# A change to a kernel

A Trainium2 kernel in raw Bass. Each change is traced through the code before it is run; then its result is given, and at the end why.

## The inputs

From the reference program:

~~~python
kernel_name = 'mk_rec_standalone_d1_rec_r8_e3acd2'
_drawn_inputs = setup_inputs
def setup_inputs(seed: int=0):
    np.random.seed(seed)
    _w = jnp.asarray
    def _rec_inputs():
        import jax
        import jax.numpy as jnp
        _rk = jax.random.key(seed)
        r_x0 = -0.000292821 + 1.00034 * jax.random.normal(jax.random.fold_in(_rk, 1), (512, 32, 64), jnp.float32)
        return r_x0
    r_x0 = _rec_inputs()
    def _L0_rec_setup():
        import jax, jax.numpy as jnp
        import numpy as np
        BATCH, FIELD, EMB = (256, 32, 64)
        LAYER_SIZES = [64, 64, 64]
        OUT_DIM = 1
        FINAL_DIM = sum(LAYER_SIZES)
        def _cin_layer(W, b, xk, x0):
            return jnp.einsum('ohm,bhd,bmd->bod', W, xk, x0) + b[None, :, None]
        key = jax.random.key(seed)
        ks = jax.random.split(key, 10)
        inp = {'x0': jax.random.normal(ks[0], (BATCH, FIELD, EMB), dtype=jnp.float32), 'W1': jax.random.normal(ks[1], (LAYER_SIZES[0], FIELD, FIELD), dtype=jnp.float32) * 0.05, 'b1': jax.random.normal(ks[2], (LAYER_SIZES[0],), dtype=jnp.float32) * 0.05, 'W2': jax.random.normal(ks[3], (LAYER_SIZES[1], LAYER_SIZES[0], FIELD), dtype=jnp.float32) * 0.05, 'b2': jax.random.normal(ks[4], (LAYER_SIZES[1],), dtype=jnp.float32) * 0.05, 'W3': jax.random.normal(ks[5], (LAYER_SIZES[2], LAYER_SIZES[1], FIELD), dtype=jnp.float32) * 0.05, 'b3': jax.random.normal(ks[6], (LAYER_SIZES[2],), dtype=jnp.float32) * 0.05, 'W_out': jax.random.normal(ks[7], (FINAL_DIM, OUT_DIM), dtype=jnp.float32) * 0.05, 'b_out': jax.random.normal(ks[8], (OUT_DIM,), dtype=jnp.float32) * 0.05}
        return inp
    _L0_rec_all = _L0_rec_setup()
    _L0_rec_in = {k: v for k, v in _L0_rec_all.items() if k in ('W1', 'b1', 'W2', 'b2', 'W3', 'b3', 'W_out', 'b_out')}
    del _L0_rec_all
    return {'r_x0': r_x0, 'L0_rec_W1': _L0_rec_in['W1'], 'L0_rec_b1': _L0_rec_in['b1'], 'L0_rec_W2': _L0_rec_in['W2'], 'L0_rec_b2': _L0_rec_in['b2'], 'L0_rec_W3': _L0_rec_in['W3'], 'L0_rec_b3': _L0_rec_in['b3'], 'L0_rec_W_out': _L0_rec_in['W_out'], 'L0_rec_b_out': _L0_rec_in['b_out']}
def setup_inputs(seed=0):
    import zlib
    import numpy as np
    out = dict(_drawn_inputs(seed))
    spreads = {}
    factors = {'L0_rec_b2': 6.441}
    for name, (base, spread) in spreads.items():
        noise = np.random.default_rng([zlib.crc32(name.encode()), seed]).standard_normal(out[name].shape)
        drawn = base * np.exp(spread * noise) if base else spread * noise
        out[name] = jnp.asarray(drawn.astype(out[name].dtype))
    for name, factor in factors.items():
        out[name] = (out[name] * factor).astype(out[name].dtype)
    return out
~~~

## The kernel

This version passes the check below. Parts that the changes do not touch are left out, as marked.

~~~python
from contextlib import ExitStack
import numpy as np
import concourse.bass as bass
from concourse import mybir
F32 = mybir.dt.float32
F32R = mybir.dt.float32r
ALU = mybir.AluOpType
ACT = mybir.ActivationFunctionType
AX_X = mybir.AxisListType.X
P = 128
FIELDS = 32
UNITS = 64
QUADS = P // FIELDS
BASE = 8
CC, DD, AC, AD = range(4)
TILES = 4
BANK = 512
KINDS = 4
MIX, MIX_HALF, EXCESS_C, EXCESS_D = range(4)
# ... lines 20 to 22 left out
def constants():
    row, col = np.arange(P)[:, None], np.arange(P)[None, :]
    is_x, is_square = row < 2 * FIELDS, col >= 2 * FIELDS
    def sums(index, fields, t):
# ... lines 27 to 29 left out
    first = np.where(row < 2 * FIELDS, sums(col, row, CC), sums(col, row, DD))
    rolls = np.concatenate([is_x & sums(col, row, t) for t in (CC, DD)] + [first], 1)
# ... lines 32 to 34 left out
    turns = np.concatenate([mix, *excess], 1)
# ... lines 36 to 39 left out
def build(nc, x, W1, b1, W2, b2, W3, b3, W_out, b_out, turns_in, rolls_in, picks_in, y):
    BATCH, _, EMB = x.shape
    BJ = 16
    COLS = BJ * EMB
    HALVES = COLS // BANK
    GRANULES = BATCH // (QUADS * BJ)
    CHUNKS = GRANULES * QUADS
    MM = FIELDS * FIELDS
    HALF = FIELDS // 2
    WIDE = FIELDS + HALF
    with ExitStack() as ctx:
        def sb(name, shape, dt=F32):
            return ctx.enter_context(nc.sbuf_tensor(name, shape, dt))
        def sem(name):
            return ctx.enter_context(nc.semaphore(name))
        acc = ctx.enter_context(nc.psum_tensor("acc", [P, 4, BANK], F32))
        sums = ctx.enter_context(nc.psum_tensor("sums", [P, 2, HALVES, BANK], F32))
        sb("unused", [P, 480])
        x_all = sb("x_all", [P, GRANULES * COLS])
        x_rep = sb("x_rep", [P, QUADS, COLS])
        parts = sb("parts", [P, 2, KINDS, COLS])
        stack = sb("stack", [P, QUADS, COLS], F32R)
        z = sb("z", [P, 2, 2, COLS])
        z_hi = sb("z_hi", [P, 2, TILES, COLS], F32R)
        z_lo = sb("z_lo", [P, 2, TILES, COLS], F32R)
        uv = sb("uv", [P, 2, COLS])
        w_hi = sb("w_hi", [P, TILES, P], F32R)
        w_lo = sb("w_lo", [P, TILES, P], F32R)
        rolls = sb("rolls", [P, 2, P], F32R)
        low_hi = sb("low_hi", [P, P], F32R)
        low_lo = sb("low_lo", [P, P], F32R)
        uv_sum = sb("uv_sum", [P, QUADS, GRANULES * BJ])
        x_sum = sb("x_sum", [P, GRANULES * BJ])
        turns = sb("turns", [P, 4, P])
        rolls_f = sb("rolls_f", [P, 3 * P])
        picks = sb("picks", [P, QUADS + 1, QUADS])
        cols = sb("cols", [P, 8])
        w3_col = sb("w3_col", [P, 1])
        v_w2 = sb("v_w2", [P, WIDE + 1])
# ... lines 79 to 88 left out
        ROW = 2 * FIELDS
        setup = x_all[:, 3 * COLS:]
        wg = setup[:, 0:WIDE * ROW]
        w3_sb = setup[:, 3 * MM:4 * MM]
        w2_sb = setup[:, 4 * MM:5 * MM]
        w1_sb = z[0:UNITS, 1, 0, 0:MM].rearrange("p (r c) -> p r c", c=FIELDS)
        rows = wg.rearrange("p (r c) -> p r c", c=ROW)
        def pair_weights(base, distances, transposed):
            step = ROW if transposed else 1
            first = base * (ROW + 1) + distances.start * step
            return bass.AP(wg.tensor, wg.offset + first, [list(wg.ap[0]), [step, len(distances)], [ROW + 1, FIELDS]])
        w3_in = [sem(f"w3_in{half}") for half in range(2)]
        w2_in, w1_in = [sem(f"w2_in{half}") for half in range(2)], sem("w1_in")
        w3_col_in, w2_col_in, cols_late_in, rolls_in_sb = sem("w3_col_in"), sem("w2_col_in"), sem("cols_late_in"), sem("rolls_in_sb")
        low_zero, table_in, rolls_ready = sem("low_zero"), sem("table_in"), sem("rolls_ready")
        v_done, v_copied, v_copied_low, v_whole = sem("v_done"), sem("v_copied"), sem("v_copied_low"), sem("v_whole")
        g_done, g_copied, g_copied_low, long_g = sem("g_done"), sem("g_copied"), sem("g_copied_low"), sem("long_g")
        wide_h, sym_done, low_done = sem("wide_h"), sem("sym_done"), sem("low_done")
        mix_in, excess_in, half_ready = sem("mix_in"), sem("excess_in"), sem("half_ready")
        first_rolls_in, rolls_zero, idle_zero = sem("first_rolls_in"), sem("rolls_zero"), sem("idle_zero")
        linear_done, linear_done_low = sem("linear_done"), sem("linear_done_low")
        first_turned, rest_turned, sq_copied = sem("first_turned"), sem("rest_turned"), sem("sq_copied")
        low_turned, first_hi, rest_hi = sem("low_turned"), sem("first_hi"), sem("rest_hi")
        first_ready, rest_ready = sem("first_ready"), sem("rest_ready")
        low_hi_done, low_ready = sem("low_hi_done"), sem("low_ready")
        x0_in, x_in = sem("x0_in"), sem("x_in")
        x0_hi_done, x_hi_done, x_lo_done = sem("x0_hi_done"), sem("x_hi_done"), sem("x_lo_done")
        sq_done, sq_hi_done, sq_lo_done = sem("sq_done"), sem("sq_hi_done"), sem("sq_lo_done")
        stack_in = [sem(f"stack_in{g}") for g in range(QUADS)]
        rep_in = [sem(f"rep_in{g}") for g in range(QUADS)]
        c_rolled, d_rolled = sem("c_rolled"), sem("d_rolled")
        ac_done, ad_done = sem("ac_done"), sem("ad_done")
        cc_hi, cc_full, cc_lo = sem("cc_hi"), sem("cc_full"), sem("cc_lo")
# ... lines 122 to 127 stand in the diff
        uv_ready, summed, x_summed = sem("uv_ready"), sem("summed"), sem("x_summed")
        beta_ready, tail_ready, y_done, y_ready, y_out = (
            sem("beta_ready"), sem("tail_ready"), sem("y_done"), sem("y_ready"), sem("y_out"))
        def over_granules(engine, body):
            body(0, 0, True)
            with engine.Fori(0, (GRANULES - 4) // 2) as pair:
# ... lines 134 to 139 left out
        G_BANKS, G_FIELDS, SPAN = 4, FIELDS // 4, BANK * 4 // FIELDS
        g_psum = acc.rearrange("p a (b c) -> p a b c", c=SPAN)
        WIDTH = FIELDS
        v_psum = acc.rearrange("p (k a) (b c) -> p k (a b) c", k=2, c=WIDTH)
        low_bank = (1, 0, 3, 2)
        up, down = slice(0, UNITS), slice(UNITS, P)
        def x_cols(G):
            return x_all[:, bass.ds(G * COLS, COLS)]
        def flat(t):
# ... lines 149 to 154 stand in the diff
            def load_x(G, landed):
                sp.dma_start(x_cols(G).rearrange("p (j d) -> p j d", d=EMB),
                             x_dram[bass.ds(G, 1)].rearrange("o p j d -> (o p) j d")).then_inc(landed, 16)
            def rep(G, g):
# ... lines 159 to 167 stand in the diff
                            sp.wait_ge((x_lo_done, sq_hi_done, sq_lo_done)[k - 1], G + 1)
# ... lines 169 to 184 stand in the diff
            rep(0, 1)
# ... lines 186 to 196 stand in the diff
                    return
                def next_rep(g):
                    sp.wait_ge(ad_done, QUADS * G + g + 1)
                    sp.nop(nofuse=True)
                    rep(G + 1, g)
# ... lines 202 to 208 stand in the diff
                    load_x(G + 2, x_in)
                for g in range(QUADS):
                    next_rep(g)
                    next_stack(g)
            over_granules(sp, granule)
            sp.wait_ge(y_ready, 1)
            sp.dma_start(y.rearrange("(p g) o -> p (g o)", g=QUADS), y_sb[:]).then_inc(y_out, 16)
# ... lines 216 to 221 stand in the diff
            pool.dma_start(cols[:, 4:5], W_out[UNITS:3 * UNITS, :]).then_inc(cols_late_in, 16)
            pool.dma_start(cols[:, 5:6], b_out.rearrange("(p o) -> p o", o=1).to_broadcast((P, 1))).then_inc(cols_late_in, 16)
            pool.dma_start(cols[0:UNITS, 0:1], b1.rearrange("(p o) -> p o", o=1)).then_inc(cols_late_in, 16)
            pool.dma_start(cols[UNITS:P, 0:1], W_out[0:UNITS, :]).then_inc(cols_late_in, 16)
            def x_low(G, slot):
                pool.wait_ge(x_hi_done, G)
                nc.gpsimd.tensor_tensor(parts[:, slot, 1, :].bitcast(F32R), x_cols(G), parts[:, slot, 0, :],
                                        ALU.subtract).then_inc(x_lo_done, 1)
            def sq_low(G, slot):
# ... lines 231 to 244 stand in the diff
                nc.gpsimd.tensor_copy(rows[0:UNITS, rows_to, cols_to], w1_sb[:, rows_from, cols_from]).then_inc(wide_h, 1)
            pool.wait_ge(w1_in, 16)
            own, more = slice(0, FIELDS), slice(FIELDS, WIDE)
# ... lines 248 to 269 stand in the diff
                    n, s = QUADS * G + g + 1, (g + 1) % 2
# ... lines 271 to 290 stand in the diff
                nc.scalar.activation(parts[:, slot, 0, :].bitcast(F32R), x_cols(G), ACT.Copy).then_inc(x_hi_done, 1)
            def square_high(G, slot):
                nc.scalar.activation(parts[:, slot, 2, :].bitcast(F32R), x_cols(G), ACT.Square).then_inc(sq_hi_done, 1)
            def square_full(G, slot):
                nc.scalar.activation(parts[:, slot, 3, :], x_cols(G), ACT.Square).then_inc(sq_done, 1)
            def squared(n, s, t, first):
                read, rounded, whole = (ac_done, cc_hi, cc_full) if t == CC else (ad_done, dd_hi, dd_full)
                act.wait_ge(read, n + 1)
                if not first:
                    act.wait_ge(used[t], n - 1)
                bank = flat(sums[:, t, :, :])
                nc.scalar.activation(z_hi[:, s, t, :], bank, ACT.Square).then_inc(rounded, 1)
                nc.scalar.activation(bank, bank, ACT.Square).then_inc(whole, 1)
            def ac_high(n, s, first):
                act.wait_ge(ac_done, n + 1)
                if not first:
                    act.wait_ge(used[AC], n - 1)
                nc.scalar.activation(z_hi[:, s, AC, :], z[:, s, 0, :], ACT.Copy).then_inc(ac_hi, 1)
            def uv_out(c, s, first):
                act.wait_ge(used[AD], c + 1)
# ... lines 311 to 315 left out
            nc.scalar.activation(low[0:UNITS, 2:4, :], low[0:UNITS, 0:2, :], ACT.Square).then_inc(table_in, 1)
            act.wait_ge(v_done, 1)
            for at in (FIELDS, UNITS + FIELDS):
                some = slice(at, at + FIELDS)
                nc.scalar.activation(v_w2[some, 0:FIELDS], v_psum[FIELDS:UNITS, 1, :, 0], ACT.Copy).then_inc(v_copied_low, 1)
                nc.scalar.activation(v_w2[some, FIELDS:WIDE], v_psum[FIELDS:UNITS, 1, 0:HALF, 0], ACT.Copy).then_inc(v_copied_low, 1)
            act.wait_ge(v_copied, 4)
            act.wait_ge(v_copied_low, 4)
            nc.scalar.activation(v_rep[:], v_w2[up, 0:FIELDS].unsqueeze(1).to_broadcast((UNITS, QUADS, FIELDS)), ACT.Copy
                                 ).then_inc(v_whole, 1)
            act.wait_ge(d_rolled, 1)
            nc.scalar.activation(z_hi[:, 0, DD, :], flat(sums[:, DD, :, :]), ACT.Square).then_inc(dd_hi, 1)
            def q_weights(bank):
                some = slice(UNITS, UNITS + FIELDS)
                act.wait_ge(g_done, bank + 1)
                nc.scalar.activation(rows[some, G_FIELDS * bank:G_FIELDS * (bank + 1), 0:WIDE],
                                     g_psum[some, bank, :, 0:WIDE], ACT.Copy).then_inc(g_copied, 1)
                nc.scalar.activation(low[some, 0:2, G_FIELDS * bank:G_FIELDS * (bank + 1)],
                                     g_psum[some, bank, :, WIDE].unsqueeze(1).to_broadcast((FIELDS, 2, G_FIELDS)),
                                     ACT.Copy).then_inc(linear_done, 1)
            q_weights(0)
            q_weights(1)
            act.wait_ge(mix_in, 16)
# ... lines 339 to 359 stand in the diff
            act.wait_ge(wide_h, 4)
            act.wait_ge(g_copied, G_BANKS)
# ... lines 362 to 369 stand in the diff
            act.wait_ge(beta_ready, 1)
            def granule(G, slot, ahead):
                first, last = isinstance(G, int) and G == 0, isinstance(G, int) and G == GRANULES - 1
                for g in range(QUADS):
                    c = QUADS * G + g
                    n, s = c + 1, (g + 1) % 2
                    early = first and g == 0
                    more = not (last and g == QUADS - 1)
# ... lines 378 to 392 stand in the diff
                        x_high(G + 2, slot)
                        square_high(G + 2, slot)
            over_granules(act, granule)
            for h in range(HALVES):
                act.wait_ge(half_done, h + 1)
                if h == 0:
                    act.wait_ge(summed, CHUNKS - 2)
                nc.scalar.activation(uv[:, 1, h * BANK:(h + 1) * BANK], acc[:, 2 + h, :],
                                     ACT.Square, bias=beta[:, 1:2]).then_inc(uv_ready, 1)
        @block.vector
        def _(dve):
            def sum_x(G, g):
                if isinstance(G, int) and G == 0:
                    dve.wait_ge(x0_in, 16)
                else:
                    dve.wait_ge(x_in, 16 * G)
                some = BJ // QUADS
                nc.vector.tensor_reduce(x_sum[:, bass.ds(G * BJ + some * g, some)],
                                        x_all[:, bass.ds(G * COLS + some * EMB * g, some * EMB)].rearrange("p (j d) -> p j d", d=EMB),
                                        AX_X, ALU.add).then_inc(x_summed, 1)
            def product(n, N, ng, s, t, first):
                dve.wait_ge(c_rolled if t == AC else d_rolled, n + 1)
                if t == AC:
                    dve.wait_ge(rep_in[ng], 16 * QUADS * (N + 1))
                if not first:
                    dve.wait_ge(LO[t], n - 1)
                nc.vector.tensor_tensor(z[:, s, t - AC, :], flat(sums[:, t - AC, :, :]), x_rep[:, ng, :],
                                        ALU.mult).then_inc(ac_done if t == AC else ad_done, 1)
            def square_low(n, s, t):
                dve.wait_ge(cc_full if t == CC else dd_full, n + 1)
                nc.vector.tensor_tensor(z_lo[:, s, t, :], flat(sums[:, t, :, :]), z_hi[:, s, t, :].bitcast(F32),
                                        ALU.subtract).then_inc(LO[t], 1)
# ... lines 425 to 432 left out
            for at in (0, UNITS):
                some = slice(at, at + FIELDS)
# ... lines 435 to 437 left out
            some = slice(UNITS + FIELDS, P)
            for step in range(G_BANKS):
                bank = low_bank[step]
                dve.wait_ge(g_done, step + 1)
                nc.vector.tensor_copy(rows[some, G_FIELDS * bank:G_FIELDS * (bank + 1), 0:WIDE],
                                      g_psum[some, bank, :, 0:WIDE]).then_inc(g_copied_low, 1)
                nc.vector.tensor_copy(low[some, 0:2, G_FIELDS * bank:G_FIELDS * (bank + 1)],
                                      g_psum[some, bank, :, WIDE].unsqueeze(1).to_broadcast((FIELDS, 2, G_FIELDS))
                                      ).then_inc(linear_done_low, 1)
            def both_orders(to, base, distances):
                nc.vector.tensor_tensor(to, pair_weights(base, distances, False), pair_weights(base, distances, True),
                                        ALU.add).then_inc(sym_done, 1)
            dve.wait_ge(wide_h, 4)
            dve.wait_ge(g_copied, G_BANKS)
            dve.wait_ge(g_copied_low, G_BANKS)
            dve.wait_ge(long_g, 1)
            both_orders(sym[:, 0:8, :], BASE, range(1, 9))
            both_orders(sym[:, 8:15, :], 0, range(9, 16))
            nc.vector.tensor_copy(sym[:, 15:16, :], pair_weights(0, range(16, 17), False)).then_inc(sym_done, 1)
            dve.wait_ge(sym_done, 3)
            nc.vector.tensor_reduce(eight[:], sym[:, 8:16, :].rearrange("p s i -> p i s"), AX_X, ALU.add).then_inc(sym_done, 1)
            dve.wait_ge(first_hi, 1)
            nc.vector.tensor_tensor(w_lo[:, CC, :], acc[:, 3, 0:P], w_hi[:, CC, :].bitcast(F32), ALU.subtract).then_inc(first_ready, 1)
            dve.wait_ge(sym_done, 4)
# ... lines 462 to 478 stand in the diff
                    c, s = QUADS * G + g, g % 2
                    n, ns = c + 1, (g + 1) % 2
# ... lines 481 to 500 stand in the diff
                        dve.wait_ge(cols_late_in, 7 * 16)
                        dve.wait_ge(beta_ready, 1)
                        nc.vector.tensor_scalar(beta_pick[:], picks[:, QUADS, :], beta[:, 0:1], None, ALU.mult).then_inc(tail_ready, 1)
                        nc.vector.tensor_copy(b23[:], cols[:, 3:4].to_broadcast((P, P))).then_inc(tail_ready, 1)
                        nc.vector.tensor_scalar(w23[:], cols[:, 4:5].to_broadcast((P, QUADS)), float(EMB), None, ALU.mult
                                                ).then_inc(tail_ready, 1)
                    sum_x(G, g)
            over_granules(dve, granule)
            for h in range(HALVES):
                dve.wait_ge(uv_ready, CHUNKS + h)
                at = (GRANULES - 1) * BJ + h * BJ // HALVES
                nc.vector.tensor_reduce(uv_sum[:, QUADS - 1, at:at + BJ // HALVES],
                                        uv[:, 1, h * BANK:(h + 1) * BANK].rearrange("p (j d) -> p j d", d=EMB),
                                        AX_X, ALU.add).then_inc(summed, 1)
            dve.wait_ge(y_done, 1)
            nc.vector.tensor_scalar(y_sb[:], sums[:, 1, 0, 0:QUADS], cols[:, 5:6], None, ALU.add).then_inc(y_ready, 1)
        @block.tensor
        def _(pe):
            def roll(n, G, g, t, first):
                pe.wait_ge(stack_in[g], 16 * KINDS * (G + 1))
                if not first:
                    pe.wait_ge(LO[t], n)
                for h in range(HALVES):
                    mm = nc.tensor.matmul(sums[:, t, h, :], rolls[:, t, :],
                                          stack[:, g, h * BANK:(h + 1) * BANK], start=True, stop=True)
                mm.then_inc(c_rolled if t == CC else d_rolled, 1)
            w3_v = w3_sb.rearrange("p (h m) -> p m h", m=FIELDS)
            w2_v = w2_sb.rearrange("p (h m) -> p m h", m=FIELDS)
            pe.wait_ge(w3_col_in, 32)
            for half in range(2):
                pe.wait_ge(w3_in[half], 16)
            for m in range(FIELDS):
                nc.tensor.matmul(v_psum[0:FIELDS, 0, m, :], w3_v[up, m, :], w3_col[up, :].to_broadcast((UNITS, WIDTH)),
                                 start=True, stop=True)
# ... lines 535 to 546 stand in the diff
            pe.wait_ge(rep_in[0], 16 * QUADS)
            first_rolls(0)
            pe.wait_ge(w2_col_in, 32)
            pe.wait_ge(v_copied, 4)
            pe.wait_ge(v_copied_low, 4)
            for half in range(2):
                pe.wait_ge(w2_in[half], 16)
            for step in range(G_BANKS):
                for at in range(G_FIELDS):
                    nc.tensor.matmul(g_psum[UNITS:UNITS + FIELDS, step, at, 0:WIDE + 1], w2_v[up, G_FIELDS * step + at, :], v_w2[up, :],
                                     start=True, stop=True)
                    bank = low_bank[step]
                    mm = nc.tensor.matmul(g_psum[UNITS + FIELDS:P, bank, at, 0:WIDE + 1], w2_v[down, G_FIELDS * bank + at, :],
                                          v_w2[down, :], start=True, stop=True)
                mm.then_inc(g_done, 1)
            def stay_busy(times):
                for _ in range(times):
                    nc.tensor.matmul(acc[:, 0, :], idle[:, 0:P], idle[:], start=True, stop=True)
            pe.wait_ge(idle_zero, 1)
            pe.wait_ge(g_copied, 1)
            pe.wait_ge(linear_done, 1)
            pe.wait_ge(g_copied_low, 2)
            pe.wait_ge(linear_done_low, 2)
            stay_busy(4)
            pe.wait_ge(half_ready, 1)
            def turn(to, t):
                return nc.tensor.matmul(to, sym[:, QUADS * t:QUADS * (t + 1), :].rearrange("p k i -> p (k i)"),
                                        turns[:, MIX_HALF if t in (CC, DD) else MIX, :], start=True, stop=True)
            pe.wait_ge(linear_done, G_BANKS)
            pe.wait_ge(g_copied, G_BANKS)
            pe.wait_ge(linear_done_low, G_BANKS)
            pe.wait_ge(g_copied_low, G_BANKS)
            pe.wait_ge(sym_done, 1)
            turn(acc[:, 3, 0:P], CC).then_inc(first_turned, 1)
            pe.wait_ge(v_whole, 1)
# ... lines 582 to 588 stand in the diff
                    mm = turn(acc[:, 2, t * P:(t + 1) * P], t)
                mm.then_inc(rest_turned, 1)
            def turn_late():
                pe.wait_ge(excess_in, 16)
                pe.wait_ge(sq_copied, 2)
                pe.wait_ge(low_done, 1)
                nc.tensor.matmul(acc[:, 3, 2 * P:3 * P], low[:].rearrange("p k m -> p (k m)"), turns[:, MIX, :], start=True, stop=False)
                nc.tensor.matmul(acc[:, 3, 2 * P:3 * P], turns[:, EXCESS_C, :], w_sq[:, CC, :], start=False, stop=False)
                nc.tensor.matmul(acc[:, 3, 2 * P:3 * P], turns[:, EXCESS_D, :], w_sq[:, DD, :], start=False, stop=True).then_inc(low_turned, 1)
            def granule(G, slot, ahead):
                first, last = isinstance(G, int) and G == 0, isinstance(G, int) and G == GRANULES - 1
                for g in range(QUADS):
                    c, s = QUADS * G + g, g % 2
                    N, ng = following(G, g)
                    early = first and g == 0
# ... lines 604 to 614 stand in the diff
                        nc.tensor.matmul(out(h), w_hi[:, t, :], cut, start=start, stop=False)
# ... lines 616 to 624 stand in the diff
                        pe.wait_ge(LO[t], c + 1)
                        for h in range(HALVES):
                            mm = rest(t, h)
                        mm.then_inc(used[t], 1)
                    def tile(t):
# ... lines 630 to 642 stand in the diff
                        pe.wait_ge(cc_lo, 1)
                        pe.wait_ge(dd_lo, 1)
# ... lines 645 to 653 stand in the diff
                    if late:
# ... lines 655 to 666 stand in the diff
                        pe.wait_ge(stack_in[1], 16 * KINDS)
# ... lines 668 to 684 stand in the diff
                            rest(AD, h).then_inc(half_done, 1)
                    else:
                        tile(AD)
            over_granules(pe, granule)
            pe.wait_ge(tail_ready, 3)
            pe.wait_ge(x_summed, CHUNKS)
            out = sums[:, 1, 0, 0:QUADS]
# ... lines 692 to 711 left out
~~~

## The check

Each version is built for the chip and then run in the instruction-level simulator with its race detector on. The run must end, and the outputs must be finite and agree with the reference within bounds. A version can fail by a data race, a semaphore race, a deadlock, NaN or inf, wrong values, a read of memory that it has not written, or a refusal by the build. The simulator fills memory that was never written with NaN and refuses most reads of bytes that still belong to an earlier tile.

## Change 1, to the kernel above

~~~diff
--- before.py
+++ after.py
@@ -122,6 +122,11 @@
         dd_hi, dd_full, dd_lo = sem("dd_hi"), sem("dd_full"), sem("dd_lo")
         ac_hi, ac_lo, ad_hi, ad_lo = sem("ac_hi"), sem("ac_lo"), sem("ad_hi"), sem("ad_lo")
         HI = {CC: cc_hi, DD: dd_hi, AC: ac_hi, AD: ad_hi}
+        first_ad_hi = sem("first_ad_hi")
+        def rounded_by(t, n):
+            if t != AD:
+                return HI[t], n + 1
+            return (first_ad_hi, 1) if isinstance(n, int) and n == 0 else (ad_hi, n)
         LO = {CC: cc_lo, DD: dd_lo, AC: ac_lo, AD: ad_lo}
         used = [sem(f"{name}_used") for name in ("cc", "dd", "ac", "ad")]
         stack_used, half_done = sem("stack_used"), sem("half_done")
@@ -149,6 +154,10 @@
             return t.rearrange("p a b -> p (a b)")
         idle = z_lo[:, 1, AD, 0:BANK]
         x_dram = x.rearrange("(G j g) m d -> G (g m) j d", j=BJ, g=QUADS)
+        w3_dram, w2_dram = W3.rearrange("o h m -> o (h m)"), W2.rearrange("o h m -> o (h m)")
+        def first_rep(queue, k):
+            queue.dma_start(x_rep[FIELDS * k:FIELDS * (k + 1), 0, :].rearrange("p (j d) -> p j d", d=EMB),
+                            x_dram[0][0:FIELDS]).then_inc(rep_in[0], 16)
         block = ctx.enter_context(nc.Block())
         @block.sync
         def _(sp):
@@ -159,9 +168,9 @@
                 for k in range(QUADS):
                     sp.dma_start(x_rep[FIELDS * k:FIELDS * (k + 1), g, :],
                                  x_all[FIELDS * g:FIELDS * (g + 1), bass.ds(G * COLS, COLS)]).then_inc(rep_in[g], 16)
-            def stack_kinds(G, g, slot):
+            def stack_kinds(G, g, slot, begins):
                 for k in range(KINDS):
-                    if g == 0:
+                    if begins:
                         if k == 0:
                             sp.wait_ge(*((x0_hi_done, 1) if isinstance(G, int) and G == 0 else (x_hi_done, G)))
                         else:
@@ -169,16 +178,12 @@
                         sp.nop(nofuse=True)
                     sp.dma_start(stack[FIELDS * k:FIELDS * (k + 1), g, :].bitcast(F32),
                                  parts[FIELDS * g:FIELDS * (g + 1), slot, k, :]).then_inc(stack_in[g], 16)
-            w3_dram, w2_dram = W3.rearrange("o h m -> o (h m)"), W2.rearrange("o h m -> o (h m)")
-            for half, some in enumerate((up, down)):
-                sp.dma_start(w3_sb[some, :], w3_dram[:, half * MM:(half + 1) * MM]).then_inc(w3_in[half], 16)
-            for some in (up, down):
-                sp.dma_start(v_w2[some, WIDE:WIDE + 1], W_out[UNITS:2 * UNITS, :]).then_inc(w2_col_in, 16)
-            for half, some in enumerate((up, down)):
-                sp.dma_start(w2_sb[some, :], w2_dram[:, half * MM:(half + 1) * MM]).then_inc(w2_in[half], 16)
-            sp.dma_start(rolls_f[:, 2 * P:], rolls_in[:, 2 * P:]).then_inc(first_rolls_in, 16)
+            sp.dma_start(w3_col[up, :], W_out[2 * UNITS:3 * UNITS, :]).then_inc(w3_col_in, 16)
+            sp.dma_start(w3_sb[up, :], w3_dram[:, 0:MM]).then_inc(w3_in[0], 16)
+            for k in range(QUADS // 2):
+                first_rep(sp, k)
+            sp.dma_start(w2_sb[up, :], w2_dram[:, 0:MM]).then_inc(w2_in[0], 16)
             sp.dma_start(w1_sb.rearrange("p r c -> p (r c)"), W1.rearrange("o h m -> o (h m)")).then_inc(w1_in, 16)
-            sp.dma_start(turns[:, MIX, :], turns_in[:, 0:P]).then_inc(mix_in, 16)
             sp.dma_start(rolls_f[up, 0:2 * P], rolls_in[up, 0:2 * P]).then_inc(rolls_in_sb, 16)
             sp.wait_ge(x0_in, 16)
             sp.nop(nofuse=True)
@@ -186,11 +191,10 @@
             load_x(1, x_in)
             sp.dma_start(turns[:, EXCESS_C:, :].rearrange("p t c -> p (t c)"), turns_in[:, P:]).then_inc(excess_in, 16)
             rep(0, 2)
-            stack_kinds(0, 0, 0)
-            stack_kinds(0, 2, 0)
             rep(0, 3)
-            stack_kinds(0, 1, 0)
-            stack_kinds(0, 3, 0)
+            stack_kinds(0, 2, 0, True)
+            for g in (0, 1, 3):
+                stack_kinds(0, g, 0, False)
             def granule(G, slot, ahead):
                 first, last = isinstance(G, int) and G == 0, isinstance(G, int) and G == GRANULES - 1
                 if last:
@@ -202,7 +206,7 @@
                 def next_stack(g):
                     sp.wait_ge(stack_used, QUADS * G + g + 1)
                     sp.nop(nofuse=True)
-                    stack_kinds(G + 1, g, 1 - slot)
+                    stack_kinds(G + 1, g, 1 - slot, g == 0)
                 sp.wait_ge(x_in, 16 * (G + 1))
                 sp.nop(nofuse=True)
                 if ahead:
@@ -216,6 +220,8 @@
             sp.wait_ge(y_out, 16)
         @block.gpsimd
         def _(pool):
+            for some in (up, down):
+                pool.dma_start(v_w2[some, WIDE:WIDE + 1], W_out[UNITS:2 * UNITS, :]).then_inc(w2_col_in, 16)
             pool.dma_start(picks[:].rearrange("p a b -> p (a b)"), picks_in).then_inc(cols_late_in, 16)
             pool.dma_start(cols[0:UNITS, 3:4], b2.rearrange("(p o) -> p o", o=1)).then_inc(cols_late_in, 16)
             pool.dma_start(cols[UNITS:P, 3:4], b3.rearrange("(p o) -> p o", o=1)).then_inc(cols_late_in, 16)
@@ -231,14 +237,13 @@
                 pool.wait_ge(sq_done, G + 1)
                 nc.gpsimd.tensor_tensor(parts[:, slot, 3, :].bitcast(F32R), parts[:, slot, 3, :], parts[:, slot, 2, :],
                                         ALU.subtract).then_inc(sq_lo_done, 1)
-            def ad_high(n, s, first):
+            def ad_high(n, s):
                 pool.wait_ge(ad_done, n + 1)
-                if not first:
-                    pool.wait_ge(used[AD], n - 1)
+                pool.wait_ge(used[AD], n - 1)
                 pool.nop(nofuse=True)
                 nc.gpsimd.tensor_copy(z_hi[:, s, AD, :], z[:, s, 1, :]).then_inc(ad_hi, 1)
             def low_of(n, s, t):
-                pool.wait_ge(HI[t], n + 1)
+                pool.wait_ge(*rounded_by(t, n))
                 nc.gpsimd.tensor_tensor(z_lo[:, s, t, :], z[:, s, t - AC, :], z_hi[:, s, t, :].bitcast(F32),
                                         ALU.subtract).then_inc(LO[t], 1)
             def widen(rows_to, rows_from, cols_to, cols_from):
@@ -248,22 +253,18 @@
             for rows_to, rows_from in ((own, own), (more, slice(0, HALF))):
                 widen(rows_to, rows_from, own, own)
                 widen(rows_to, rows_from, more, slice(0, HALF))
+            pool.wait_ge(g_copied, 2)
+            pool.wait_ge(g_copied_low, 2)
+            nc.gpsimd.tensor_copy(rows[down, FIELDS:WIDE, 0:WIDE], rows[down, 0:HALF, 0:WIDE]).then_inc(long_g, 1)
+            pool.wait_ge(sym_done, 6)
+            low_of(0, 0, AC)
             pool.wait_ge(x0_in, 16)
             nc.gpsimd.tensor_copy(parts[:, 0, 0, :].bitcast(F32R), x_cols(0)).then_inc(x0_hi_done, 1)
             pool.wait_ge(x0_hi_done, 1)
             nc.gpsimd.tensor_tensor(parts[:, 0, 1, :].bitcast(F32R), x_cols(0), parts[:, 0, 0, :],
                                     ALU.subtract).then_inc(x_lo_done, 1)
-            pool.wait_ge(x_lo_done, 1)
-            pool.wait_ge(g_copied, 2)
-            pool.wait_ge(g_copied_low, 2)
-            nc.gpsimd.tensor_copy(rows[down, FIELDS:WIDE, 0:WIDE], rows[down, 0:HALF, 0:WIDE]).then_inc(long_g, 1)
-            pool.wait_ge(ac_done, 1)
-            pool.wait_ge(long_g, 1)
-            nc.gpsimd.tensor_copy(z_hi[:, 0, AC, :], z[:, 0, 0, :]).then_inc(ac_hi, 1)
-            pool.wait_ge(sym_done, 6)
-            low_of(0, 0, AC)
+            low_of(0, 0, AD)
             sq_low(0, 0)
-            low_of(0, 0, AD)
             def granule(G, slot, ahead):
                 first, last = isinstance(G, int) and G == 0, isinstance(G, int) and G == GRANULES - 1
                 for g in range(QUADS):
@@ -271,20 +272,23 @@
                     if last and g == QUADS - 1:
                         continue
                     low_of(n, s, AC)
-                    ad_high(n, s, first and g == 0)
+                    if not (first and g < 2):
+                        ad_high(n, s)
                     low_of(n, s, AD)
-                    if first and g == 1:
-                        sq_low(1, 1)
+                    if first and g < 2:
+                        (x_low, sq_low)[g](1, 1)
                     if g >= 2 and ahead:
                         (x_low, sq_low)[g - 2](G + 2, slot)
             over_granules(pool, granule)
         @block.scalar
         def _(act):
-            for some in (up, down):
-                act.dma_start(w3_col[some, :], W_out[2 * UNITS:3 * UNITS, :]).then_inc(w3_col_in, 16)
-            for k in range(QUADS):
-                act.dma_start(x_rep[FIELDS * k:FIELDS * (k + 1), 0, :].rearrange("p (j d) -> p j d", d=EMB),
-                              x_dram[0][0:FIELDS]).then_inc(rep_in[0], 16)
+            act.dma_start(w3_col[down, :], W_out[2 * UNITS:3 * UNITS, :]).then_inc(w3_col_in, 16)
+            act.dma_start(w3_sb[down, :], w3_dram[:, MM:2 * MM]).then_inc(w3_in[1], 16)
+            act.dma_start(rolls_f[:, 2 * P:], rolls_in[:, 2 * P:]).then_inc(first_rolls_in, 16)
+            for k in range(QUADS // 2, QUADS):
+                first_rep(act, k)
+            act.dma_start(w2_sb[down, :], w2_dram[:, MM:2 * MM]).then_inc(w2_in[1], 16)
+            act.dma_start(turns[:, MIX, :], turns_in[:, 0:P]).then_inc(mix_in, 16)
             act.dma_start(x_cols(0).rearrange("p (j d) -> p j d", d=EMB), x_dram[0]).then_inc(x0_in, 16)
             def x_high(G, slot):
                 act.wait_ge(x_in, 16 * G)
@@ -339,21 +343,21 @@
             nc.scalar.activation(turns[:, MIX_HALF, :], turns[:, MIX, :], ACT.Copy, scale=0.5).then_inc(half_ready, 1)
             q_weights(2)
             q_weights(3)
-            act.wait_ge(ac_done, 1)
-            nc.scalar.activation(z_hi[:, 0, CC, :], flat(sums[:, CC, :, :]), ACT.Square).then_inc(cc_hi, 1)
+            ac_high(0, 0, True)
             act.wait_ge(first_turned, 1)
             nc.scalar.activation(w_hi[:, CC, :], acc[:, 3, 0:P], ACT.Copy).then_inc(first_hi, 1)
+            nc.scalar.activation(z_hi[:, 0, CC, :], flat(sums[:, CC, :, :]), ACT.Square).then_inc(cc_hi, 1)
             nc.scalar.activation(flat(sums[:, CC, :, :]), flat(sums[:, CC, :, :]), ACT.Square).then_inc(cc_full, 1)
+            act.wait_ge(rest_turned, 1)
+            nc.scalar.activation(flat(w_hi[:, DD:, :]), acc[:, 2, P:], ACT.Copy).then_inc(rest_hi, 1)
+            act.wait_ge(ad_done, 1)
+            nc.scalar.activation(flat(sums[:, DD, :, :]), flat(sums[:, DD, :, :]), ACT.Square).then_inc(dd_full, 1)
+            nc.scalar.activation(z_hi[:, 0, AD, :], z[:, 0, 1, :], ACT.Copy).then_inc(first_ad_hi, 1)
             act.wait_ge(x0_in, 16)
             square_high(0, 0)
-            act.wait_ge(rest_turned, 1)
-            nc.scalar.activation(flat(w_hi[:, DD:, :]), acc[:, 2, P:], ACT.Copy).then_inc(rest_hi, 1)
             square_full(0, 0)
             act.wait_ge(first_ready, 1)
             nc.scalar.activation(w_sq[:, CC, :], acc[:, 3, 0:P], ACT.Copy).then_inc(sq_copied, 1)
-            act.wait_ge(ad_done, 1)
-            nc.scalar.activation(flat(sums[:, DD, :, :]), flat(sums[:, DD, :, :]), ACT.Square).then_inc(dd_full, 1)
-            nc.scalar.activation(z_hi[:, 0, AD, :], z[:, 0, 1, :], ACT.Copy).then_inc(ad_hi, 1)
             act.wait_ge(rest_ready, 1)
             nc.scalar.activation(w_sq[:, DD, :], acc[:, 2, P:2 * P], ACT.Copy).then_inc(sq_copied, 1)
             act.wait_ge(table_in, 1)
@@ -362,8 +366,6 @@
             act.wait_ge(g_copied_low, G_BANKS)
             nc.scalar.activation(low[:, 2:4, :], pair_weights(0, range(0, 1), False).to_broadcast((P, 2, FIELDS)), ACT.Copy
                                  ).then_inc(low_done, 1)
-            act.wait_ge(rolls_in_sb, 16)
-            nc.scalar.activation(rolls[up].rearrange("p t c -> p (t c)"), rolls_f[up, 0:2 * P], ACT.Copy).then_inc(rolls_ready, 1)
             act.wait_ge(low_turned, 1)
             nc.scalar.activation(low_hi[:], acc[:, 3, 2 * P:3 * P], ACT.Copy).then_inc(low_hi_done, 1)
             nc.scalar.activation(beta[:], acc[:, 2, 0:2], ACT.Copy).then_inc(beta_ready, 1)
@@ -378,15 +380,21 @@
                     if more:
                         squared(n, s, CC, early)
                         ac_high(n, s, early)
-                    if first and g < 2:
-                        act.wait_ge(x_in, 16)
-                        (square_high, square_full)[g](1, 1)
+                    if first and g == 1:
+                        square_full(1, 1)
+                        act.wait_ge(stack_used, 1)
                     if not early:
                         uv_out(c - 1, s, first and g < 3)
                     if g == 3 and ahead:
                         square_full(G + 2, slot)
                     if more:
                         squared(n, s, DD, early)
+                    if early:
+                        act.wait_ge(rolls_in_sb, 16)
+                        nc.scalar.activation(rolls[up].rearrange("p t c -> p (t c)"), rolls_f[up, 0:2 * P], ACT.Copy
+                                             ).then_inc(rolls_ready, 1)
+                        x_high(1, 1)
+                        square_high(1, 1)
                     if g == 2 and ahead:
                         for quad in range(QUADS):
                             act.wait_ge(stack_in[quad], 16 * KINDS * (G + 1))
@@ -462,17 +470,17 @@
             wrap = FIELDS - BASE
             nc.vector.tensor_tensor(sym[:, 7, 0:wrap], sym[:, 7, 0:wrap], eight[:, BASE:], ALU.subtract).then_inc(sym_done, 1)
             nc.vector.tensor_tensor(sym[:, 7, wrap:], sym[:, 7, wrap:], eight[:, 0:BASE], ALU.subtract).then_inc(sym_done, 1)
-            square_low(0, 0, CC)
             dve.wait_ge(dd_hi, 1)
             product(0, 0, 0, 0, AD, True)
             dve.wait_ge(rest_hi, 1)
             nc.vector.tensor_tensor(flat(w_lo[:, DD:, :]), acc[:, 2, P:], flat(w_hi[:, DD:, :]).bitcast(F32),
                                     ALU.subtract).then_inc(rest_ready, 1)
-            dve.wait_ge(x_in, 16)
-            nc.vector.tensor_copy(parts[:, 1, 0, :].bitcast(F32R), x_cols(1)).then_inc(x_hi_done, 1)
-            dve.wait_ge(x_hi_done, 1)
-            nc.vector.tensor_tensor(parts[:, 1, 1, :].bitcast(F32R), x_cols(1), parts[:, 1, 0, :],
-                                    ALU.subtract).then_inc(x_lo_done, 1)
+            square_low(0, 0, CC)
+            def ad_high(n, s):
+                dve.wait_ge(ad_done, n + 1)
+                if n > 1:
+                    dve.wait_ge(used[AD], n - 1)
+                nc.vector.tensor_copy(z_hi[:, s, AD, :], z[:, s, 1, :]).then_inc(ad_hi, 1)
             def granule(G, slot, ahead):
                 first, last = isinstance(G, int) and G == 0, isinstance(G, int) and G == GRANULES - 1
                 for g in range(QUADS):
@@ -481,20 +489,26 @@
                     N, ng = following(G, g)
                     early = first and g == 0
                     more = not (last and g == QUADS - 1)
-                    if early:
+                    ahead_of_ac = first and g != 2
+                    if ahead_of_ac:
                         square_low(c, s, DD)
                     if more:
                         product(n, N, ng, ns, AC, early)
-                    if not early:
+                    if not ahead_of_ac:
                         square_low(c, s, DD)
                     if early:
+                        product(n, N, ng, ns, AD, early)
+                        ad_high(n, ns)
                         dve.wait_ge(low_hi_done, 1)
                         dve.wait_ge(beta_ready, 1)
                         nc.vector.tensor_tensor(low_lo[:], acc[:, 3, 2 * P:3 * P], low_hi[:].bitcast(F32), ALU.subtract
                                                 ).then_inc(low_ready, 1)
-                    if more:
+                        square_low(n, ns, CC)
+                    elif more:
                         square_low(n, ns, CC)
                         product(n, N, ng, ns, AD, early)
+                        if first and g == 1:
+                            ad_high(n, ns)
                     if not early:
                         sum_uv(c - 1, ns, G if g else G - 1, (g + 3) % 4)
                     if not more:
@@ -535,12 +549,12 @@
                 mm = nc.tensor.matmul(v_psum[FIELDS:UNITS, 1, m, :], w3_v[down, m, :], w3_col[down, :].to_broadcast((UNITS, WIDTH)),
                                       start=True, stop=True)
             mm.then_inc(v_done, 1)
-            def first_rolls(n):
+            def first_rolls(g):
                 for t in (CC, DD):
                     for h in range(HALVES):
                         k = HALVES * t + h
                         some = slice(FIELDS * k, FIELDS * (k + 1))
-                        mm = nc.tensor.matmul(sums[:, t, h, :], rolls_f[some, 2 * P:], x_rep[some, n, h * BANK:(h + 1) * BANK],
+                        mm = nc.tensor.matmul(sums[:, t, h, :], rolls_f[some, 2 * P:], x_rep[some, g, h * BANK:(h + 1) * BANK],
                                               start=True, stop=True)
                     mm.then_inc(c_rolled if t == CC else d_rolled, 1)
             pe.wait_ge(first_rolls_in, 16)
@@ -582,7 +596,7 @@
             pe.wait_ge(cols_late_in, 7 * 16)
             nc.tensor.matmul(acc[:, 2, 0:1], v_rep[:].rearrange("p g m -> p (g m)"), cols[0:UNITS, 3:4], start=True, stop=True)
             nc.tensor.matmul(acc[:, 2, 1:2], turns[:, MIX, :], cols[:, 0:1], start=True, stop=True)
-            stay_busy(2)
+            stay_busy(3)
             def turn_rest():
                 pe.wait_ge(sym_done, 6)
                 for t in (DD, AC, AD):
@@ -604,11 +618,11 @@
                     final = last and g == QUADS - 1
                     def out(h):
                         return acc[:, 2 * s + h, :]
-                    def lows(start):
+                    def lows(start, g=g, s=s, stop=False):
                         for h in range(HALVES):
                             cut = stack[:, g, h * BANK:(h + 1) * BANK]
-                            nc.tensor.matmul(out(h), low_hi[:], cut, start=start, stop=False)
-                            mm = nc.tensor.matmul(out(h), low_lo[:], cut, start=False, stop=False)
+                            nc.tensor.matmul(acc[:, 2 * s + h, :], low_hi[:], cut, start=start, stop=False)
+                            mm = nc.tensor.matmul(acc[:, 2 * s + h, :], low_lo[:], cut, start=False, stop=stop)
                         mm.then_inc(stack_used, 1)
                     def rounded(t, h, start):
                         cut = z_hi[:, s, t, h * BANK:(h + 1) * BANK]
@@ -616,9 +630,9 @@
                         nc.tensor.matmul(out(h), w_lo[:, t, :], cut, start=False, stop=False)
                     def rest(t, h):
                         return nc.tensor.matmul(out(h), w_hi[:, t, :], z_lo[:, s, t, h * BANK:(h + 1) * BANK],
-                                                start=False, stop=t == AD)
+                                                start=False, stop=t == AD and not early)
                     def all_rounded(t, start=False):
-                        pe.wait_ge(HI[t], c + 1)
+                        pe.wait_ge(*rounded_by(t, c))
                         for h in range(HALVES):
                             rounded(t, h, start)
                     def all_rest(t):
@@ -630,13 +644,13 @@
                         all_rounded(t)
                         all_rest(t)
                     if early:
+                        turn_rest()
                         pe.wait_ge(first_ready, 1)
                         all_rounded(CC, True)
-                        turn_rest()
-                        all_rest(CC)
                         pe.wait_ge(rest_ready, 1)
                         all_rounded(DD)
                         all_rounded(AC)
+                        all_rest(CC)
                         all_rest(AC)
                         all_rest(DD)
                         pe.wait_ge(rep_in[1], 16 * QUADS)
@@ -645,9 +659,6 @@
                         first_rolls(1)
                         turn_late()
                         all_rounded(AD)
-                        pe.wait_ge(low_ready, 1)
-                        pe.wait_ge(stack_in[0], 16 * KINDS)
-                        lows(False)
                         all_rest(AD)
                         continue
                     late = first and g == 1
@@ -655,12 +666,15 @@
                         pe.wait_ge(rolls_zero, 1)
                         pe.wait_ge(rolls_ready, 1)
                         pe.wait_ge(beta_ready, 1)
+                        pe.wait_ge(low_ready, 1)
                         all_rounded(CC, True)
                         all_rounded(AC)
                         all_rest(CC)
-                        roll(c + 1, N, ng, CC, False)
                         all_rounded(DD)
                         all_rest(AC)
+                        roll(c + 1, N, ng, CC, False)
+                        pe.wait_ge(stack_in[0], 16 * KINDS)
+                        lows(False, 0, 0, True)
                         all_rest(DD)
                         roll(c + 1, N, ng, DD, False)
                         all_rounded(AD)
@@ -668,17 +682,23 @@
                         lows(False)
                         all_rest(AD)
                         continue
-                    if not final:
+                    from_x = first and g == QUADS - 1
+                    if not (final or from_x):
                         roll(c + 1, N, ng, CC, False)
                     pe.wait_ge(uv_ready, c - 1)
                     lows(True)
                     tile(CC)
                     tile(AC)
-                    if not final:
+                    if from_x:
+                        pe.wait_ge(rep_in[0], 16 * QUADS * 2)
+                        pe.wait_ge(cc_lo, c + 1)
+                        pe.wait_ge(dd_lo, c + 1)
+                        first_rolls(0)
+                    elif not final:
                         roll(c + 1, N, ng, DD, False)
                     tile(DD)
                     if final:
-                        pe.wait_ge(HI[AD], c + 1)
+                        pe.wait_ge(*rounded_by(AD, c))
                         pe.wait_ge(LO[AD], c + 1)
                         for h in range(HALVES):
                             rounded(AD, h, False)
~~~

### Trace

1. Hunks in order.
 - `first_ad_hi` and `rounded_by` are added. AD's rounding of chunk 0 gets its own semaphore, and chunk n waits for `ad_hi` at n.
 - `first_rep` and the DRAM views move out of the queue body.
 - SP: `stack_kinds` takes `begins`. The weight loads are split between SP and ACT, and the granule 0 stacks go in the order 2, 0, 1, 3.
 - Pool: it loads `v_w2`'s last column and drops the first AC rounding. `ad_high` starts at chunk 3, and `x_low(1, 1)` is added.
 - ACT: the prologue is reordered, and `rolls_ready` and `x_high(1, 1)` move into g 0. A `stack_used` wait is added.
 - DVE: it loses the granule 1 split, gains `ad_high` for chunks 1 and 2, and reorders products.
 - PE: `first_rolls(g)`, `stay_busy(3)`, chunk 0's `lows` moved into chunk 1, and a `from_x` path for granule 0, g 3.

2. Sizes: the batch of 512 gives `GRANULES` = 8, `COLS` = 1024, `HALVES` = 2. `acc` holds banks for out(h) = `acc[:, 2 * s + h]`; `sums` holds two banks for CC and two for DD. No SBUF tensor grows.

3. Prologue loads. `rep_in[0]` gets two increments of 16 from each of SP and ACT, 64 in all, and PE waits for 64. `w3_col_in` gets 32 from SP and ACT. `w3_in` and `w2_in` get 16 each, and `w2_col_in` gets 32 from Pool. Full counts are awaited in each case. `rep(1, 0)` raises `rep_in[0]` only after `ad_done` 1, which needs the earlier waits to have passed. These close.

4. Does `ad_hi` mix increments from two engines? DVE gives 1 and 2 (chunks 1, 2), Pool gives 3 onward. Pool reaches its first `ad_high` (n = 3) only after `low_of(2, 0, AD)` waited for `ad_hi` 2. The order is fixed. Chunk 0 uses `(first_ad_hi, 1)` in both Pool and PE.

5. Can `ad_high` overwrite live data? n = 1 writes `z_hi[:, 1, AD]` for the first time. n = 2 writes slot 0 after `used[AD]` 1, which follows PE's `all_rest(AD)` of chunk 0. Pool's `z_lo[:, 0, AD]` write is then behind `ad_hi` 2 as well. `idle` is `z_lo[:, 1, AD]`; its new writer waits for `ad_hi` 1, after `d_rolled` 2. PE issues that roll behind every `stay_busy`, and the Trainium skill (TensorE) has matmuls complete in program order. This closes.

6. Prologue PSUM banks. ACT's `ac_high(0, 0, True)` waits for `ac_done` 1 before both CC squares, so DVE's read of CC is finished. DVE's AD product waits for `dd_hi` 1, and ACT's in-place DD square waits for `ad_done` 1. `turn_rest` writes bank 2. `all_rounded(CC, True)` uses banks 0 and 1. `turn_late` writes bank 3 after `sq_copied` 2. Chunk 1 starts banks 2 and 3 after `beta_ready` and `low_ready`. No overlap appears.

7. Is there a cycle around chunk 0's late `lows`? ACT at g 1 runs the CC square of chunk 2, needing `ac_done` 3, so `c_rolled` 3. PE issues `roll(2, ..., CC)` before `lows(False, 0, 0, True)`, with `stack_in[2]` loaded first by SP. `lows` then needs `stack_in[0]` 64, which needs `sq_lo_done` 1. Pool gives that after `first_ad_hi`. ACT's wait for `stack_used` 1 is then met. `rolls_ready` comes in ACT's g 0, after `ad_done` 2, which DVE issues before its `low_hi_done` wait. No cycle. ACT reads banks 0 and 1 for `uv_out(0)` only after `stack_used` 1, so the late accumulation is complete.

8. Granule 1's parts. ACT `x_high(1, 1)` waits for `x_in` 16, Pool `x_low(1, 1)` waits for `x_hi_done` 1, and `sq_low(1, 1)` waits for `sq_done` 2, given by ACT in g 1. SP's stack for granule 1 waits for `x_hi_done` 1 and 2 on the other three. Counts agree.

9. `from_x` at G 0, g 3 (c 3): the CC and DD rolls of chunk 4 come from `x_rep[:, 0]` after `rep_in[0]` 128. They overwrite `sums` after `cc_lo` 4 and `dd_lo` 4. DVE runs `square_low(3, s, DD)` before the chunk 4 product because g is not 2, so `dd_lo` 4 does not hang on `c_rolled` 5. `rep(2, 0)` waits for `ad_done` 5, which follows both rolls. The new reads of `x_rep` are ordered.

10. What went with the skipped `roll`? It held `pe.wait_ge(stack_in[g], 16 * KINDS * (G + 1))`, for N = 1, ng = 0: `stack_in[0]` at 128. `lows` itself has no wait; it reads `stack[:, g, ...]` on the strength of the roll one chunk earlier. For chunks 1, 2 and 3 of granule 0 the waits remain: `stack_in[1]` 64 in chunk 1, and the rolls for quads 2 and 3.

11. Granule 1, g 0 (c 4): `early`, `late` and `from_x` are false. PE runs `roll(5, 1, 1, CC, False)`, waiting for `stack_in[1]` 128 and `cc_lo` 5, then `uv_ready` 3, then `lows(True)` on `stack[:, 0, ...]`. The four DMAs of `stack_kinds(1, 0, 1, True)` write that buffer and increment only `stack_in[0]`. PE has last waited for that semaphore at 64, in chunk 1.

12. Does another path close it? SP issues the quad 0 stack before the quad 1 stack on one queue, so `stack_in[1]` 128 shows the quad 0 DMAs were issued. The Trainium skill's page on DMA states that completion is not FIFO per issuing engine and that only a DMA's own full semaphore count shows its data landed. SP waits for no `stack_in` between the two. ACT's `act.wait_ge(stack_in[quad], ...)` at g 2 of granule 0 asks for 64, and for 128 only at g 2 of granule 1. `uv_ready` 3, `cc_lo` 5 and the product's `rep_in[0]` 128 carry nothing of those DMAs. Nothing orders the writes with PE's reads.

13. The remaining final-chunk hunk only swaps in `rounded_by(AD, 31)`, that is `ad_hi` 31; DVE's 2 plus Pool's 29 (chunks 3 to 31) make 31. It closes.

14. Forecast: the rearranged prologue, the split AD semaphore and the late `lows` hold. The `from_x` path drops the only wait between the quad 0 stack DMAs of granule 1 and `lows(True)` of chunk 4. The missing order exists on every schedule, even if the data usually lands in time, so a data race on `stack[:, 0]` is the expected first report. The remaining doubt is whether the detector counts same-queue DMAs as ordered.

Verdict before the run: it fails with a data race (chance of passing: 10 in 100).

### Result

The version passed the check. It also gave the right result on a Trainium2 chip.

## Why change 1 passed

A near version failed with a semaphore race:

~~~text
SemaphoreRace: DVE (I-1327) increments semaphore 169:ad_hi from 1 to 2 and is not ordered after Pool (I-526)'s wait for it >= 1, which can be met by Activation (I-826) (incremented it to 1) and also by this update: on hardware the wait may pass after either.
~~~

From that version to this one (the hunks that bear on the fault; 3 others are left out):

~~~diff
--- before.py
+++ after.py
@@ -123,4 +123,9 @@
         ac_hi, ac_lo, ad_hi, ad_lo = sem("ac_hi"), sem("ac_lo"), sem("ad_hi"), sem("ad_lo")
         HI = {CC: cc_hi, DD: dd_hi, AC: ac_hi, AD: ad_hi}
+        first_ad_hi = sem("first_ad_hi")
+        def rounded_by(t, n):
+            if t != AD:
+                return HI[t], n + 1
+            return (first_ad_hi, 1) if isinstance(n, int) and n == 0 else (ad_hi, n)
         LO = {CC: cc_lo, DD: dd_lo, AC: ac_lo, AD: ad_lo}
         used = [sem(f"{name}_used") for name in ("cc", "dd", "ac", "ad")]
@@ -239,5 +244,5 @@
                 nc.gpsimd.tensor_copy(z_hi[:, s, AD, :], z[:, s, 1, :]).then_inc(ad_hi, 1)
             def low_of(n, s, t):
-                pool.wait_ge(HI[t], n + 1)
+                pool.wait_ge(*rounded_by(t, n))
                 nc.gpsimd.tensor_tensor(z_lo[:, s, t, :], z[:, s, t - AC, :], z_hi[:, s, t, :].bitcast(F32),
                                         ALU.subtract).then_inc(LO[t], 1)
@@ -348,5 +353,5 @@
             act.wait_ge(ad_done, 1)
             nc.scalar.activation(flat(sums[:, DD, :, :]), flat(sums[:, DD, :, :]), ACT.Square).then_inc(dd_full, 1)
-            nc.scalar.activation(z_hi[:, 0, AD, :], z[:, 0, 1, :], ACT.Copy).then_inc(ad_hi, 1)
+            nc.scalar.activation(z_hi[:, 0, AD, :], z[:, 0, 1, :], ACT.Copy).then_inc(first_ad_hi, 1)
             act.wait_ge(x0_in, 16)
             square_high(0, 0)
@@ -625,7 +631,7 @@
                     def rest(t, h):
                         return nc.tensor.matmul(out(h), w_hi[:, t, :], z_lo[:, s, t, h * BANK:(h + 1) * BANK],
-                                                start=False, stop=t == AD)
+                                                start=False, stop=t == AD and not early)
                     def all_rounded(t, start=False):
-                        pe.wait_ge(HI[t], c + 1)
+                        pe.wait_ge(*rounded_by(t, c))
                         for h in range(HALVES):
                             rounded(t, h, start)
@@ -693,5 +699,5 @@
                     tile(DD)
                     if final:
-                        pe.wait_ge(HI[AD], c + 1)
+                        pe.wait_ge(*rounded_by(AD, c))
                         pe.wait_ge(LO[AD], c + 1)
                         for h in range(HALVES):
~~~

The version keeps each AD rounding tied to one possible producer. In the near version ACT rounded chunk 0 and incremented `ad_hi` to 1, and DVE incremented it to 2. DVE's increment was ordered neither after Pool's wait for 1 nor after ACT's increment, so the message says either could meet it. Now ACT signals `first_ad_hi`, and `return (first_ad_hi, 1) if isinstance(n, int) and n == 0 else (ad_hi, n)` sends Pool and PE there for chunk 0. DVE gives `ad_hi` 1 and 2. Pool adds 3 only after `low_of(2, 0, AD)` has seen 2. The last wait is for 31 = 2 + 29. The deciding rule is in the message.

The other risk is `lows(True)` of chunk 4 reading `stack[:, 0]` with no wait for `stack_in[0]` at 128. Just before it, `roll(c + 1, N, ng, CC, False)` waits for `stack_in[1]` at 128. Both sets are SP DMAs of 32 partitions, quad 0 issued first. By the skill's DMA page that shape gives k = 16, and each engine's increment lands after all its earlier writes, so the count covers quad 0. Which rule the simulator used is not printed.

The trace in hindsight. Step 12 went wrong: "only a DMA's own full semaphore count shows its data landed". The Trainium skill's DMA page denies FIFO completion for a later DMA on fewer engines, its example being k = 1 after k = 16. It also makes each engine's own semaphore increment a strongly ordered write behind all earlier writes of that engine. The engine counts were never worked out. `stack[FIELDS * k:FIELDS * (k + 1), g, :]` and its `parts` source both have 32 partitions, so each DMA uses all 16 engines, and the full `stack_in[1]` count covers quad 0. "Nothing orders the writes with PE's reads" was therefore false, and so was step 14's race "on every schedule". Step 10 was right that the direct wait for `stack_in[0]` at 128 is gone. Step 4 correctly closed the risk that the near version's message shows.

To carry over. When a change drops a wait on one HWDGE DMA but keeps one on a later DMA of the same queue, work out k for both from their slowest dims; here equal k = 16 and strongly ordered increments carry the order. When a semaphore gains a producer on another engine, check that each new increment is ordered, for every wait it could also meet, after that wait or after the increments that the wait counted.
